# A change to a kernel

A Trainium2 kernel in Tile. Each change is traced through the code before it is run; then its result is given, and at the end why.

## The inputs

From the reference program:

~~~python
kernel_name = 'mk_xattn_seq_d2_seqx_r4_71e0de'
~~~

The reference program's inputs, by name, type and shape:

~~~text
x: float32 [1, 2048, 256]
ctx_1024: float32 [1, 1601, 256]
mask_1x1xSxS_ik0: int32 [1, 1, 2048, 2048]
L0_xattn_attn_qkv_w: float32 [256, 768]
L0_xattn_attn_qkv_b: float32 [768]
L0_xattn_attn_proj_w: float32 [256, 256]
L0_xattn_attn_proj_b: float32 [256]
L0_xattn_crs_qkv_w: float32 [256, 768]
L0_xattn_crs_qkv_b: float32 [768]
L0_xattn_crs_proj_w: float32 [256, 256]
L0_xattn_crs_proj_b: float32 [256]
L0_xattn_mlp_fc1_w: float32 [256, 1024]
L0_xattn_mlp_fc1_b: float32 [1024]
L0_xattn_mlp_fc2_w: float32 [1024, 256]
L0_xattn_mlp_fc2_b: float32 [256]
L0_xattn_ada_w: float32 [256, 2304]
L0_xattn_ada_b: float32 [2304]
L1_xattn_sa_qw: float32 [256, 256]
L1_xattn_sa_qb: float32 [256]
L1_xattn_sa_kw: float32 [256, 256]
L1_xattn_sa_kb: float32 [256]
L1_xattn_sa_vw: float32 [256, 256]
L1_xattn_sa_vb: float32 [256]
L1_xattn_sa_ow: float32 [256, 256]
L1_xattn_sa_ob: float32 [256]
L1_xattn_ca_qw: float32 [256, 256]
L1_xattn_ca_qb: float32 [256]
L1_xattn_ca_kw: float32 [256, 256]
L1_xattn_ca_kb: float32 [256]
L1_xattn_ca_vw: float32 [256, 256]
L1_xattn_ca_vb: float32 [256]
L1_xattn_ca_ow: float32 [256, 256]
L1_xattn_ca_ob: float32 [256]
L1_xattn_w1: float32 [256, 1024]
L1_xattn_b1: float32 [1024]
L1_xattn_w2: float32 [1024, 256]
L1_xattn_b2: float32 [256]
L1_xattn_g1: float32 [256]
L1_xattn_be1: float32 [256]
L1_xattn_g2: float32 [256]
L1_xattn_be2: float32 [256]
L1_xattn_g3: float32 [256]
L1_xattn_be3: float32 [256]
~~~

## The kernel

This version passes the check below. Lines that stand in the diff are not repeated here, as marked.

~~~python
from contextlib import ExitStack
import numpy as np
import concourse.bass as bass
import concourse.tile as tile
from concourse import bacc, mybir
from concourse.bass_utils import run_bass_kernel_spmd
from concourse.masks import make_identity
from concourse._compat import with_exitstack
F32 = mybir.dt.float32
F32R = mybir.dt.float32r
BF16 = mybir.dt.bfloat16
I32 = mybir.dt.int32
AF = mybir.ActivationFunctionType
ALU = mybir.AluOpType
AX = mybir.AxisListType
PSUM = bass.MemoryType.PSUM
DRAM = bass.MemoryType.DRAM
P = 128
D = 256
H = 16
HD = 16
NG = 4
S = 2048
SC = 1601
DFF = 1024
BLK = 512
NB = S // BLK
TPB = BLK // P
SCALE = 0.25
MASKED = -float(2**32)
CLAMP = float(2**31)
PH = 32
ONE = HD
# ... lines 34 to 39 stand in the diff
def two_layers(ctx: ExitStack, tc: tile.TileContext, a: dict, out: bass.AP):
    nc = tc.nc
    def pool(name, bufs=1, **kw):
        return ctx.enter_context(tc.tile_pool(name=name, bufs=bufs, **kw))
    ctx.enter_context(tc.manual_schedule(engines={mybir.EngineType.PE}))
    sb = pool("sb")
    ps = pool("ps", space=PSUM)
# ... lines 47 to 54 stand in the diff
    nc.vector.tensor_copy(ident16, ident)
    ones = sb.tile([P, 1], F32, tag="ones", name="ones")
# ... lines 57 to 64 stand in the diff
        v = ident.rearrange("p (c x) -> p c x", c=2)[:, :, 2 * i : 2 * i + 2]
        nc.vector.tensor_reduce(col, v, AX.XY, ALU.add)
# ... lines 67 to 87 stand in the diff
    src = a["cols"][:, :32].rearrange("(c i r) (t w g) -> g i c r t w", c=2, i=2, t=4, w=2)
    for g in range(NG):
        for i in range(2):
            at = (2 * g + i) * HD
            for c in range(2):
                nc.sync.dma_start(qkb[at : at + HD, :, :, c], src[g, i, c, :HD])
    mod_dr = dr.tile([2, 9 * D], F32, tag="mod", name="mod_dr")
    def load_rows(first, n, gate=None):
        t = sb.tile([P, 3, D], F32, tag="rows", name="rows")
        nc.sync.dma_start(
            t[:, :n, :], a["rows"][:, first * D : (first + n) * D].partition_broadcast(P)
        )
        if gate is not None:
            at = (gate * 3 + 2) * D
            for h in range(2):
                nc.sync.dma_start(
                    t[:, 1 + h, :], mod_dr[h : h + 1, at : at + D].partition_broadcast(P)
                )
# ... lines 106 to 142 stand in the diff
        for k in range(2):
            nc.tensor.matmul(
                m[:2, :n], lhsT=cT[:, k, :], rhs=ada_w[:, k, n0 : n0 + n], start=k == 0, stop=k == 1
            )
        nc.vector.tensor_tensor(mod[:, n0 : n0 + n], m[:2, :n], ada_b[:, n0 : n0 + n], ALU.add)
    nc.sync.dma_start(mod_dr, mod)
    m = one_ps()
    for w in range(3):
        for t in range(2):
            for k in range(2):
                i = (w * 2 + t) * 2 + k
                at = (w * 3 + t) * D + k * P
                nc.tensor.transpose(m[:, 2 * i : 2 * i + 2], mod[:, at : at + P], ident[:2, :2])
    modc = sb.tile([P, 3, 2, 2, 2], F32, tag="modc", name="modc")
    nc.vector.tensor_copy(modc.rearrange("p w t k h -> p (w t k h)"), m[:, :24])
    for w in range(3):
        v = modc[:, w, 1, :, :].rearrange("p k h -> p (k h)")
        nc.vector.tensor_scalar(v, v, 1.0, None, ALU.add)
    def stage(shape, dtype=F32, name="t"):
        return sb.tile(shape, dtype, tag="stage", bufs=3, name=name)
    def normalized(dst, src, eps):
        st = sb.tile([P, TPB, 6], F32, tag="bn", bufs=2, name="bn")
        mv = sb.tile([P, TPB, 2], F32, tag="mv", bufs=2, name="mv")
        for i in range(TPB):
            nc.vector.bn_stats(st[:, i, :], src[:, i, :])
            nc.vector.bn_aggr(mv[:, i, :], st[:, i, :])
        ve = sb.tile([P, TPB], F32, tag="ve", bufs=2, name="ve")
        nc.vector.tensor_scalar(ve, mv[:, :, 1], eps, None, ALU.add)
        rs = sb.tile([P, TPB], F32, tag="rs", bufs=2, name="rs")
        nc.gpsimd.tensor_tensor(rs, ve, minus_half, ALU.pow)
        for i in range(TPB):
            nc.vector.tensor_scalar(
                dst[:, i, :], src[:, i, :], mv[:, i, 0:1], rs[:, i : i + 1], ALU.subtract, ALU.mult
            )
    def transposed(src, n, evacuate):
        hT = sb.tile([P, 2, BLK], F32, tag="hT", bufs=2, name="hT")
        s = big_ps()
        for k in range(2):
            for i in range((n + P - 1) // P):
                r = min(P, n - i * P)
                nc.tensor.transpose(
                    s[:, k, i * P : i * P + r], src[:r, i, k * P : (k + 1) * P], ident[:r, :r]
                )
            evacuate(k, hT[:, k, :n], s[:, k, :n])
        return hT
    def evac_copy(k, dst, src):
        if k == 0:
# ... lines 190 to 199 stand in the diff
            if k == 0:
                nc.scalar.activation(dst, src, AF.Identity, bias=shift, scale=scale)
            else:
                nc.vector.tensor_scalar(dst, src, scale, shift, ALU.mult, ALU.add)
        return transposed(xn, BLK, evac)
    def halves(wqk, t, w, hT, b, n):
        s = big_ps()
        for c in range(2):
            for k in range(2):
                nc.tensor.matmul(
                    s[:, c, :n], lhsT=wqk[:, k, w, c, :], rhs=hT[:, k, :n],
                    start=k == 0, stop=k == 1,
                )
        hi = stage([P, 2, BLK], F32R, name="hi")
        lo = stage([P, 2, BLK], F32R, name="lo")
        for c in range(2):
            bias = qkb[:, t, w, c : c + 1]
            nc.scalar.activation(hi[:, c, :n], s[:, c, :n], AF.Identity, bias=bias)
            nc.vector.scalar_tensor_tensor(
                lo[:, c, :n], s[:, c, :n], bias, hi[:, c, :n].bitcast(F32), ALU.add, ALU.subtract
            )
        d = dr.tile([2, 2, P, BLK], F32, tag="qh" if w == 0 else "kh", bufs=NB, name="qk_dr")
        for i, t in enumerate((hi, lo)):
            nc.sync.dma_start(
                d[i, :, :, :n].rearrange("c p t -> p c t"), t[:, :, :n].bitcast(F32)
            )
        return d
    def spread(dst, d, slots, p0, p1, n):
        for c in range(2):
            for i, half in enumerate(slots):
                at = 64 * c + HD * i
                nc.sync.dma_start(
                    dst[at : at + HD].bitcast(F32),
                    d[half, c, p0 * HD : p1 * HD, :n].rearrange("(q d) t -> d q t", d=HD),
                )
    def project_keys(wqk, wvb, t, kT, V, hT, b, n):
        wv, bv = wvb
        even = n + n % 2
        if n % 2:
            nc.vector.tensor_copy(hT[:, :, n : n + 1], hT[:, :, n - 1 : n])
        d = halves(wqk, t, 1, hT, b, even)
        spread(kT[:, :, b * BLK : b * BLK + even], d, KSLOT, 0, NP, even)
        s = big_ps().rearrange("p a (t d) -> p (a t) d", d=D)
        for i in range((n + P - 1) // P):
            r = min(P, n - i * P)
            for k in range(2):
                nc.tensor.matmul(
                    s[:r, i, :], lhsT=hT[:, k, i * P : i * P + r], rhs=wv[:, k, :],
                    start=k == 0, stop=k == 1,
                )
        for r, i0, i1 in ((P, 0, n // P), (n % P, n // P, n // P + 1)):
            if r and i1 > i0:
                dst = V[:r, b * TPB + i0 : b * TPB + i1, : H * VW]
                nc.vector.tensor_tensor(
                    dst.rearrange("p t (h d) -> p t h d", h=H)[:, :, :, :HD],
                    s[:r, i0:i1, :].rearrange("p t (h d) -> p t h d", h=H),
                    along(bv[:r], i1 - i0, r).rearrange("p t (h d) -> p t h d", h=H),
                    ALU.add,
                )
    def attention(wp, kT, V, queries, keys, finish, masked=False):
        if masked:
            m = one_ps()
            for kt in range(S // P):
                nc.tensor.matmul(
                    m[:1, :VROW], lhsT=ones, rhs=V[:, kt, :],
                    start=kt == 0, stop=kt == S // P - 1,
# ... lines 266 to 305 stand in the diff
                    nc.tensor.matmul(
                        s[:, h, :nn],
                        lhsT=u["q"][64 * h : 64 * h + 64, i, qt * P : (qt + 1) * P],
                        rhs=kT[64 * h : 64 * h + 64, 2 * g + i, k0 + c : k0 + c + nn],
                        start=True, stop=True,
                    )
                if masked:
# ... lines 313 to 319 stand in the diff
                else:
# ... lines 321 to 373 stand in the diff
                    nc.tensor.matmul(
                        s[:r, h, :],
                        lhsT=kT[64 * h : 64 * h + 64, 2 * g + i, at : at + r],
                        rhs=u["q"][64 * h : 64 * h + 64, i, :],
                        start=True, stop=False,
                    )
                for h in range(2):
                    nc.tensor.matmul(
                        s[:r, h, :],
                        lhsT=sel[64 * h : 64 * h + 64, i, :r],
                        rhs=u["nm"][64 * h : 64 * h + 64, :],
                        start=False, stop=not masked,
                    )
# ... lines 387 to 537 stand in the diff
        if not w:
            mlp0 = load_mlp(0)
# ... lines 540 to 565 stand in the diff
    kT, V = key_tiles()
    for b in range(NB):
        n = min(BLK, SC - b * BLK)
        c = stage([P, TPB, D], name="c")
        full = n // P
        if full:
            nc.sync.dma_start(
                c[:, :full, :],
                a["ctx"][b * BLK : b * BLK + full * P, :].rearrange("(t p) d -> p t d", p=P),
            )
        if n % P:
            nc.sync.dma_start(c[: n % P, full, :], a["ctx"][b * BLK + full * P : b * BLK + n, :])
        hT = transposed(c, n, evac_copy)
# ... lines 579 to 595 stand in the diff
    t[..., :HD] = w.reshape(*w.shape[:-1], NG, 4, HD)
    return t.reshape(*w.shape[:-1], NG, P)
def _by_partition(w):
    w = np.asarray(w)
    w = w.reshape(w.shape[0] // P, P, -1)
    return np.ascontiguousarray(w.transpose(1, 0, 2)).reshape(P, -1)
def _attn_weights(q, k, v, p):
    qk = np.stack([_padded(q), _padded(k)], axis=1)
    return np.concatenate([_by_partition(qk), _by_partition(v), _by_partition(p)], axis=1)
def _attn_cols(q, k):
    k = _padded(k).reshape(NG, 4, PH)
    k[:, :, ONE] = 1.0
    return np.concatenate([_padded(q).T, k.reshape(NG, P).T], axis=1)
def kernel(**inputs):
    i = {k: np.asarray(v) for k, v in inputs.items()}
    attn = []
    for name in ("attn", "crs"):
        w, b = i[f"L0_xattn_{name}_qkv_w"], i[f"L0_xattn_{name}_qkv_b"]
        attn.append(
            {
                **{c: (w[:, n * D : (n + 1) * D], b[n * D : (n + 1) * D]) for n, c in enumerate("qkv")},
                "o": (i[f"L0_xattn_{name}_proj_w"], i[f"L0_xattn_{name}_proj_b"]),
            }
        )
    for name in ("sa", "ca"):
        attn.append({c: (i[f"L1_xattn_{name}_{c}w"], i[f"L1_xattn_{name}_{c}b"]) for c in "qkvo"})
    cols = [_attn_cols(t["q"][1], t["k"][1]) for t in attn]
    cols += [i["L0_xattn_mlp_fc1_b"].reshape(-1, P).T, i["L1_xattn_b1"].reshape(-1, P).T]
    rows = [
        *(t["v"][1] for t in attn),
        attn[0]["o"][1], attn[1]["o"][1], i["L0_xattn_mlp_fc2_b"],
        attn[2]["o"][1], i["L1_xattn_g1"], i["L1_xattn_be1"],
        attn[3]["o"][1], i["L1_xattn_g2"], i["L1_xattn_be2"],
        i["L1_xattn_b2"], i["L1_xattn_g3"], i["L1_xattn_be3"],
    ]
    arrays = {
        "x": i["x"].reshape(S, D),
        "ctx": i["ctx_1024"].reshape(SC, D),
        "mask": i["mask_1x1xSxS_ik0"].reshape(S, S),
        "ada_w": _by_partition(i["L0_xattn_ada_w"]).reshape(P, 2, 9 * D),
        "ada_b": i["L0_xattn_ada_b"].reshape(1, -1),
        "cols": np.concatenate(cols, axis=1),
        "rows": np.concatenate(rows).reshape(1, -1),
        "w_mlp0": np.concatenate(
            [_by_partition(i["L0_xattn_mlp_fc1_w"]), _by_partition(i["L0_xattn_mlp_fc2_w"])], axis=1
        ),
        "w_mlp1": np.concatenate([_by_partition(i["L1_xattn_w1"]), _by_partition(i["L1_xattn_w2"])], axis=1),
    }
    for n, t in enumerate(attn):
        arrays[f"w_attn{n}"] = _attn_weights(*(t[c][0] for c in "qkvo"))
    nc = bacc.Bacc("TRN2", target_bir_lowering=False, num_devices=1)
    fed, args = {}, {}
    for name, v in arrays.items():
        v = np.ascontiguousarray(v)
        fed[f"in_{name}"] = v
        args[name] = nc.dram_tensor(
            f"in_{name}", v.shape, mybir.dt.from_np(v.dtype), kind="ExternalInput"
        ).ap()
    out = nc.dram_tensor("out", (S, D), F32, kind="ExternalOutput").ap()
    with tile.TileContext(nc) as tc:
        two_layers(tc, args, out)
    r = run_bass_kernel_spmd(nc, [fed], core_ids=[0])
    return r.results[0]["out"].reshape(1, S, D)
~~~

## The check

Each version is built for the chip and then run in the instruction-level simulator with its race detector on. The run must end, and the outputs must be finite and agree with the reference within bounds. A version can fail by a data race, a semaphore race, a deadlock, NaN or inf, wrong values, a read of memory that it has not written, or a refusal by the build. The simulator fills memory that was never written with NaN and refuses most reads of bytes that still belong to an earlier tile. Tile gives a tile its slot at its first write; tiles of one tag take their slots in the order in which the code first writes them, while other ready work may be reordered; a deadlock over slots is found when the kernel is built.

## Change 1, to the kernel above

~~~diff
--- before.py
+++ after.py
@@ -34,6 +34,10 @@
 VW = HD + 1
 VROW = H * VW + PH - VW
 NP = H // 2
+EB = 5
+WB = 5
+HB = 9
+AHEAD = 4
 QSLOT = (0, 0, 1, 1)
 KSLOT = (0, 1, 0, 1)
 @with_exitstack
@@ -47,8 +51,10 @@
     dr = pool("dr", space=DRAM)
     def big_ps(dtype=F32):
         return ps.tile([P, 2, BLK], dtype, tag="s", bufs=3, name="s_ps")
-    def one_ps(dtype=F32, tag="m"):
-        return ps.tile([P, BLK], dtype, tag=tag, bufs=1, name=f"{tag}_ps")
+    small = [1]
+    def one_ps(dtype=F32, n=None):
+        n = small[0] if n is None else n
+        return ps.tile([P, BLK], dtype, tag=f"m{n}", bufs=1, name=f"m{n}_ps")
     ident = sb.tile([P, P], F32, tag="ident", name="ident")
     make_identity(nc, ident)
     ident16 = sb.tile([P, P], BF16, tag="ident16", name="ident16")
@@ -57,8 +63,16 @@
     nc.gpsimd.memset(ones, 1.0)
     minus_half = sb.tile([P, TPB], F32, tag="minus_half", name="minus_half")
     nc.gpsimd.memset(minus_half, -0.5)
-    negpad = sb.tile([P, TPB, P], F32, tag="negpad", name="negpad")
-    nc.gpsimd.memset(negpad, 0.0)
+    identR = sb.tile([P, P], F32R, tag="identR", name="identR")
+    nc.vector.tensor_copy(identR, ident)
+    negpad = sb.tile([P, TPB, P], F32R, tag="negpad", name="negpad")
+    zero = sb.tile([P, TPB, P], F32, tag="osb", bufs=2, name="zero")
+    nc.gpsimd.memset(zero, 0.0)
+    nc.vector.tensor_copy(negpad, zero)
+    fold = sb.tile([P, 2, 4, HD], F32, tag="fold", name="fold")
+    heads = ident.rearrange("p (j r) -> p j r", j=4)
+    nc.vector.tensor_copy(fold[:, 0], heads[:, :, :HD])
+    nc.vector.tensor_copy(fold[:, 1], heads[:, :, ONE : ONE + 1].to_broadcast([P, 4, HD]))
     sel = sb.tile([P, 2, P], F32R, tag="sel", name="sel")
     for i in range(2):
         col = sb.tile([P, 1], F32, tag=f"col{i}", name="col")
@@ -67,21 +81,22 @@
         nc.vector.tensor_copy(sel[:, i, :], col.to_broadcast([P, P]))
     c2 = sb.tile([2, D], F32, tag="o", name="c2")
     nc.sync.dma_start(c2, a["ctx"][0:2, :])
-    ada_w = sb.tile([P, 2, 9 * D], F32, tag="kT", name="ada_w")
+    pre = sb.tile([P, 3, 9 * D], F32, tag="kT", name="pre")
+    ada_w, mod = pre[:, :2, :], pre[:2, 2, :]
     nc.sync.dma_start(ada_w, a["ada_w"])
-    ada_b = sb.tile([2, 9 * D], F32, tag="hidden", name="ada_b")
+    ada_b = sb.tile([2, 9 * D], F32, tag="V", name="ada_b")
     nc.sync.dma_start(ada_b, a["ada_b"].partition_broadcast(2))
-    x = sb.tile([P, S // P, D], F32, tag="x", name="x")
     def along(row, n=TPB, parts=P):
         return row.unsqueeze(1).to_broadcast([parts, n, D])
-    def block_of(b):
-        return x[:, b * TPB : (b + 1) * TPB, :]
-    def load_x(b):
-        nc.sync.dma_start(
-            block_of(b), a["x"][b * BLK : (b + 1) * BLK, :].rearrange("(t p) d -> p t d", p=P)
-        )
-    for b in range(NB):
-        load_x(b)
+    def x_in(b):
+        return a["x"][b * BLK : (b + 1) * BLK, :].rearrange("(t p) d -> p t d", p=P)
+    def load_x(src, b):
+        t = sb.tile([P, TPB, D], F32, tag="x", bufs=2, name="x")
+        nc.sync.dma_start(t, x_in(b) if src is None else src[b])
+        return t
+    def store_x(dst, b, t):
+        d = dst[b] = dr.tile([P, TPB, D], F32, tag="xs", bufs=2 * NB, name="x_dr")
+        nc.sync.dma_start(d, t)
     cols = sb.tile([P, 48], F32, tag="cols", name="cols")
     nc.sync.dma_start(cols, a["cols"])
     qkb = sb.tile([P, 4, 2, 2], F32, tag="qkb", name="qkb")
@@ -106,37 +121,35 @@
         return t
     def load_attn(n):
         w = a[f"w_attn{n}"]
-        t = sb.tile([P, 2, 2, 2, P], F32, tag="w_qk", name="w_qk")
-        src = w[:, :2048].rearrange(
-            "p (k w g c i r) -> p k w c g i r", k=2, w=2, g=NG, c=2, i=2
-        )
+        t = sb.tile([P, 2, 2, 2, P], F32, tag="q", bufs=3, name="w_qk")
         for k in range(2):
+            raw = sb.tile([P, 2 * BLK], F32, tag="e", bufs=EB, name="w_raw")
+            nc.sync.dma_start(raw, w[:, k * 2 * BLK : (k + 1) * 2 * BLK])
+            src = raw.rearrange("p (w g c i r) -> p w c g i r", w=2, g=NG, c=2, i=2)
             for qk in range(2):
                 for c in range(2):
-                    for i in range(2):
-                        nc.sync.dma_start(
-                            t[:, k, qk, c, :].rearrange("p (g i d) -> p g i d", g=NG, i=2)[:, :, i, :],
-                            src[:, k, qk, c, :, i, :HD],
-                        )
+                    nc.gpsimd.tensor_copy(
+                        t[:, k, qk, c, :].rearrange("p (g i d) -> p g i d", g=NG, i=2),
+                        src[:, qk, c, :, :, :HD],
+                    )
         wvp = sb.tile([P, 2, 2, D], F32, tag="w_vp", name="w_vp")
         nc.sync.dma_start(wvp, w[:, 2048:].rearrange("p (w k c) -> p w k c", w=2, k=2))
         bv = sb.tile([P, D], F32, tag="bv", name="bv")
         nc.sync.dma_start(bv, a["rows"][:, n * D : (n + 1) * D].partition_broadcast(P))
         return t, (wvp[:, 0], bv), wvp[:, 1]
     def load_mlp(i):
-        t = sb.tile([P, 4096], F32, tag="w_mlp", name="w_mlp")
-        nc.sync.dma_start(t, a[f"w_mlp{i}"])
-        w1 = t[:, :2048].rearrange("p (k c) -> p k c", k=2)
-        w2 = t[:, 2048:].rearrange("p (k c) -> p k c", k=DFF // P)
-        return w1, w2
-    sc2 = sb.tile([2, D], F32, tag="e", bufs=3, name="sc2")
+        t = []
+        for n in range(4):
+            t.append(sb.tile([P, 1024], F32, tag="w_mlp", bufs=WB, name="w_mlp"))
+            nc.sync.dma_start(t[n], a[f"w_mlp{i}"][:, n * 1024 : (n + 1) * 1024])
+        return t[:2], [v.rearrange("p (f c) -> p f c", c=D) for v in t[2:]]
+    sc2 = sb.tile([2, D], F32, tag="e", bufs=EB, name="sc2")
     nc.scalar.activation(sc2, c2, AF.Silu)
     m = one_ps()
     for k in range(2):
         nc.tensor.transpose(m[:, 2 * k : 2 * k + 2], sc2[:, k * P : (k + 1) * P], ident[:2, :2])
     cT = sb.tile([P, 2, 2], F32, tag="cT", name="cT")
     nc.vector.tensor_copy(cT.rearrange("p k t -> p (k t)"), m[:, :4])
-    mod = sb.tile([2, 9 * D], F32, tag="V", name="mod")
     for n0 in range(0, 9 * D, BLK):
         n = min(BLK, 9 * D - n0)
         m = one_ps()
@@ -190,10 +203,10 @@
             nc.scalar.copy(dst, src)
         else:
             nc.vector.tensor_copy(dst, src)
-    def modulated(w, b):
+    def modulated(w, b, src):
         half = b // (NB // 2)
         xn = stage([P, TPB, D], name="xn")
-        normalized(xn, block_of(b), 1e-6)
+        normalized(xn, load_x(src, b), 1e-6)
         def evac(k, dst, src):
             shift = modc[:, w, 0, k, half : half + 1]
             scale = modc[:, w, 1, k, half : half + 1]
@@ -266,40 +279,48 @@
                 )
             vsum = sb.tile([1, VROW], F32, tag="vsum", name="vsum")
             nc.scalar.copy(vsum, m[:1, :VROW])
-        block: dict = {}
-        def mask_tile(b, qt, i):
-            if qt == 0 and i == 0:
-                block[b]["bias"] = sb.tile([P, TPB, S], BF16, tag="w_mlp", name="bias")
-            raw = stage([P, S // 2], I32, name="raw")
-            q0 = b * BLK + qt * P
-            nc.sync.dma_start(raw, a["mask"][q0 : q0 + P, i * (S // 2) : (i + 1) * (S // 2)])
-            nc.vector.tensor_scalar(
-                block[b]["bias"][:, qt, i * (S // 2) : (i + 1) * (S // 2)],
-                raw, 0.0, MASKED, ALU.is_equal, ALU.mult,
-            )
-        def mask_transposed(b, kt):
-            if kt == 0:
-                block[b]["biasT"] = sb.tile([P, S // P, BLK], BF16, tag="hidden", name="biasT")
+        block: list = [{} for _ in range(NB)]
+        def mask_rows(b, qt):
+            t = sb.tile([P, S], BF16, tag="w_mlp", bufs=WB, name="bias")
+            block[b].setdefault("bias", []).append(t)
+            for i in range(2):
+                raw = stage([P, S // 2], I32, name="raw")
+                q0 = b * BLK + qt * P
+                nc.sync.dma_start(raw, a["mask"][q0 : q0 + P, i * (S // 2) : (i + 1) * (S // 2)])
+                nc.gpsimd.tensor_scalar(
+                    t[:, i * (S // 2) : (i + 1) * (S // 2)], raw, 0.0, MASKED, ALU.is_equal, ALU.mult
+                )
+        def mask_columns(b, kt):
+            if kt % 2 == 0:
+                t = sb.tile([P, 2, BLK], BF16, tag="hidden", bufs=HB, name="biasT")
+                block[b].setdefault("biasT", []).append(t)
             m = one_ps(BF16)
             for qt in range(TPB):
                 nc.tensor.transpose(
                     m[:, qt * P : (qt + 1) * P],
-                    block[b]["bias"][:, qt, kt * P : (kt + 1) * P],
+                    block[b]["bias"][qt][:, kt * P : (kt + 1) * P],
                     ident16,
                 )
-            nc.scalar.copy(block[b]["biasT"][:, kt, :], m)
+            nc.scalar.copy(block[b]["biasT"][kt // 2][:, kt % 2, :], m)
+        def load_queries(u):
+            u["q"] = sb.tile([P, 2, BLK], F32R, tag="q", bufs=3, name="q")
+            spread(u["q"], queries[u["b"]], QSLOT, 2 * u["g"], 2 * u["g"] + 2, BLK)
         def maxima(u):
             b, g = u["b"], u["g"]
             k0, nk = keys(b)
             nk += nk % 2
             chunks = [(c, min(BLK, nk - c)) for c in range(0, nk, BLK)]
-            def begin():
-                if g == 0:
-                    block[b] = {}
-                q = u["q"] = sb.tile([P, 2, BLK], F32R, tag="q", bufs=3, name="q")
-                spread(q, queries[b], QSLOT, 2 * g, 2 * g + 2, BLK)
-                u["pm"] = sb.tile([P, TPB, 2, 2, len(chunks)], F32, tag="pm", bufs=2, name="pm")
+            u["chunks"] = len(chunks)
             def pair(qt, n, i):
+                if "pm" not in u:
+                    u["pm"] = sb.tile(
+                        [P, TPB, 2, 2, len(chunks)], F32, tag="pm", bufs=2, name="pm"
+                    )
+                if masked and n == 0 and i == 0:
+                    if g == 0 and b == 0:
+                        mask_rows(b, qt)
+                    if g == NG - 1 and b + 1 < NB:
+                        mask_rows(b + 1, qt)
                 c, nn = chunks[n]
                 s = big_ps()
                 for h in range(2):
@@ -313,7 +334,7 @@
                     for h in range(2):
                         nc.vector.tensor_tensor_reduce(
                             out=s[:, h, :], in0=s[:, h, :],
-                            in1=block[b]["bias"][:, qt, c : c + nn],
+                            in1=block[b]["bias"][qt][:, c : c + nn],
                             scale=1.0, scalar=-3.0e38, op0=ALU.add, op1=ALU.max,
                             accum_out=u["pm"][:, qt, h, i, n : n + 1],
                         )
@@ -321,53 +342,56 @@
                     nc.vector.tensor_reduce(
                         u["pm"][:, qt, :, i, n], s[:, :, :nn], AX.X, ALU.max
                     )
-            def end():
-                neg = sb.tile([P, TPB, 2, 2], F32, tag="neg", bufs=2, name="neg")
-                nc.vector.tensor_reduce(
-                    neg.rearrange("p t c i -> p (t c i)"),
-                    u["pm"].rearrange("p t c i n -> p (t c i) n"), AX.X, ALU.max, negate=True,
-                )
-                if masked:
-                    if g == 0:
-                        flag = sb.tile([P, TPB], F32, tag="flag", name="flag")
-                        nc.vector.tensor_scalar(flag, neg[:, :, 0, 0], CLAMP, None, ALU.is_gt)
-                        m = one_ps()
-                        for qt in range(TPB):
-                            nc.tensor.matmul(
-                                m[:1, qt * P : (qt + 1) * P], lhsT=flag[:, qt : qt + 1], rhs=ident,
-                                start=True, stop=True,
-                            )
-                        block[b]["none"] = sb.tile([1, BLK], F32, tag="none", name="none")
-                        nc.vector.tensor_copy(block[b]["none"], m[:1, :])
-                    nc.vector.tensor_scalar(neg, neg, CLAMP, None, ALU.min)
-                v = negpad.rearrange("p t (c x) -> p t c x", c=2)
-                nhi = sb.tile([P, TPB, 2, 2], F32R, tag="nhi", bufs=2, name="nhi")
-                nc.vector.tensor_copy(nhi, neg)
-                nc.vector.tensor_copy(v[:, :, :, 0:3:2], nhi.bitcast(F32))
-                nc.vector.tensor_tensor(
-                    v[:, :, :, 1:4:2], neg, nhi.bitcast(F32), ALU.subtract
-                )
+            return [
+                lambda qt=qt, n=n, i=i: pair(qt, n, i)
+                for qt in range(TPB) for n in range(len(chunks)) for i in range(2)
+            ]
+        def negated(u):
+            neg = sb.tile([P, TPB, 2, 2], F32, tag="neg", bufs=2, name="neg")
+            nc.vector.tensor_reduce(
+                neg.rearrange("p t c i -> p (t c i)"),
+                u["pm"].rearrange("p t c i n -> p (t c i) n"), AX.X, ALU.max, negate=True,
+            )
+            if masked:
+                if u["g"] == 0:
+                    flag = sb.tile([P, TPB], F32, tag="flag", bufs=2, name="flag")
+                    nc.vector.tensor_scalar(flag, neg[:, :, 0, 0], CLAMP, None, ALU.is_gt)
+                    block[u["b"]]["flag"] = flag
+                nc.vector.tensor_scalar(neg, neg, CLAMP, None, ALU.min)
+            v = negpad.rearrange("p t (c x) -> p t c x", c=2)
+            nc.vector.tensor_copy(v[:, :, :, 0:3:2], neg)
+            nc.vector.tensor_tensor(
+                v[:, :, :, 1:4:2], neg, v[:, :, :, 0:3:2].bitcast(F32), ALU.subtract
+            )
+        def as_rows(u):
+            b = u["b"]
+            if masked and u["g"] == 0:
                 m = one_ps()
                 for qt in range(TPB):
-                    nc.tensor.transpose(m[:, qt * P : (qt + 1) * P], negpad[:, qt, :], ident)
-                u["nm"] = sb.tile([P, BLK], F32R, tag="nm", bufs=2, name="nm")
-                nc.vector.tensor_copy(u["nm"], m)
-            steps = [begin]
+                    nc.tensor.matmul(
+                        m[:1, qt * P : (qt + 1) * P], lhsT=block[b]["flag"][:, qt : qt + 1],
+                        rhs=ident, start=True, stop=True,
+                    )
+                block[b]["none"] = sb.tile([1, BLK], F32, tag="none", name="none")
+                nc.vector.tensor_copy(block[b]["none"], m[:1, :])
+            m = one_ps()
             for qt in range(TPB):
-                if masked and g == 0:
-                    steps += [lambda qt=qt, i=i: mask_tile(b, qt, i) for i in range(2)]
-                for n in range(len(chunks)):
-                    steps += [lambda qt=qt, n=n, i=i: pair(qt, n, i) for i in range(2)]
-            return steps + [end]
-        def weighted(u):
+                nc.tensor.matmul(
+                    m[:, qt * P : (qt + 1) * P], lhsT=negpad[:, qt, :], rhs=identR,
+                    start=True, stop=True,
+                )
+            u["nm"] = sb.tile([P, BLK], F32R, tag="nm", bufs=2, name="nm")
+            nc.scalar.copy(u["nm"], m)
+        def weights_of(u):
             b, g = u["b"], u["g"]
             k0, nk = keys(b)
-            tiles = [(c // P, min(P, nk - c)) for c in range(0, nk, P)]
-            av = u["av"] = one_ps(tag="av")
-            made: dict = {}
+            u["tiles"] = tiles = [(c // P, min(P, nk - c)) for c in range(0, nk, P)]
+            u["e"] = {}
             def pair(kt, r, i):
                 if masked and g == 0 and i == 0:
-                    mask_transposed(b, kt)
+                    for k in ([0, 1, 2] if kt == 0 else [kt + 2]):
+                        if k < S // P:
+                            mask_columns(b, k)
                 s = big_ps()
                 at = k0 + kt * P
                 for h in range(2):
@@ -387,151 +411,190 @@
                 if masked:
                     for h in range(2):
                         nc.tensor.matmul(
-                            s[:, h, :], lhsT=ident16, rhs=block[b]["biasT"][:, kt, :],
+                            s[:, h, :], lhsT=ident16, rhs=block[b]["biasT"][kt // 2][:, kt % 2, :],
                             start=False, stop=True,
                         )
-                e = sb.tile([P, 2, BLK], F32, tag="e", bufs=3, name="e")
+                e = u["e"][kt, i] = sb.tile([P, 2, BLK], F32, tag="e", bufs=EB, name="e")
                 nc.scalar.activation(e[:r], s[:r], AF.Exp, scale=SCALE)
-                made[kt, i] = e
-            def values(kt, r):
+            return [lambda kt=kt, r=r, i=i: pair(kt, r, i) for kt, r in tiles for i in range(2)]
+        def values_of(u):
+            b, g = u["b"], u["g"]
+            k0, _ = keys(b)
+            tiles = u["tiles"]
+            def add(kt, r, hf):
+                if kt == 0 and hf == 0:
+                    u["av"] = one_ps(n=u["i"] % 2)
                 last = kt == tiles[-1][0]
+                cut = slice(hf * (BLK // 2), (hf + 1) * (BLK // 2))
                 for j in range(4):
-                    e = made[kt, j % 2]
+                    e = u["e"][kt, j % 2]
                     h = NG * g + j
                     nc.tensor.matmul(
-                        av[PH * j : PH * (j + 1), :],
+                        u["av"][PH * j : PH * (j + 1), cut],
                         lhsT=V[:r, k0 // P + kt, h * VW : h * VW + PH],
-                        rhs=e[:r, j // 2, :],
+                        rhs=e[:r, j // 2, cut],
                         start=kt == 0,
                         stop=last and not masked,
                     )
                     if last and masked:
                         nc.tensor.matmul(
-                            av[PH * j : PH * (j + 1), :],
+                            u["av"][PH * j : PH * (j + 1), cut],
                             lhsT=vsum[:, h * VW : h * VW + PH],
-                            rhs=block[b]["none"],
+                            rhs=block[b]["none"][:, cut],
                             start=False, stop=True,
                         )
-            steps = []
-            for n, (kt, r) in enumerate(tiles):
-                steps.append(lambda kt=kt, r=r: pair(kt, r, 0))
-                steps.append(lambda kt=kt, r=r: pair(kt, r, 1))
-                if n:
-                    steps[-1] = (lambda f, p: lambda: (f(), values(*p)))(steps[-1], tiles[n - 1])
-            steps.append(lambda: values(*tiles[-1]))
-            return steps
+            return [lambda kt=kt, r=r, hf=hf: add(kt, r, hf) for kt, r in tiles for hf in range(2)]
+        def copy_sums(u):
+            u["sums"] = sb.tile([P, BLK], F32, tag="osb", bufs=2, name="osb")
+            nc.scalar.copy(u["sums"], u["av"])
         def divide(u):
             b, g = u["b"], u["g"]
-            osb = sb.tile([P, BLK], F32, tag="osb", name="osb")
-            nc.scalar.copy(osb, u["av"])
             if g == 0:
-                block[b]["o"] = sb.tile([P, TPB, D], F32, tag="o", name="o")
+                block[b]["oT"] = sb.tile([P, 2, BLK], F32, tag="hT", bufs=2, name="oT")
             m = one_ps()
-            for qt in range(TPB):
-                nc.tensor.transpose(m[:, qt * P : (qt + 1) * P], osb[:, qt * P : (qt + 1) * P], ident)
-            m4 = m.rearrange("p (t j r) -> p t j r", t=TPB, r=PH)
-            rd = sb.tile([P, TPB, 4], F32, tag="rd", bufs=2, name="rd")
-            nc.vector.reciprocal(rd, m4[:, :, :, ONE])
+            nc.tensor.matmul(
+                m, lhsT=fold.rearrange("p w j d -> p (w j d)"), rhs=u["sums"], start=True, stop=True
+            )
+            rd = sb.tile([P // 2, BLK], F32, tag="osb", bufs=2, name="rd")
+            nc.vector.reciprocal(rd, m[P // 2 :, :])
+            at = (g % 2) * (P // 2)
             nc.vector.tensor_tensor(
-                block[b]["o"][:, :, g * 64 : (g + 1) * 64].rearrange("p t (j d) -> p t j d", d=HD),
-                m4[:, :, :, :HD],
-                rd.unsqueeze(3).to_broadcast([P, TPB, 4, HD]),
-                ALU.mult,
-            )
-        def project(b):
-            o = block[b]["o"]
-            s = big_ps()
-            for k in range(2):
-                for qt in range(TPB):
-                    nc.tensor.transpose(
-                        s[:, k, qt * P : (qt + 1) * P], o[:, qt, k * P : (k + 1) * P], ident
-                    )
-            oT = sb.tile([P, 2, BLK], F32, tag="hT", bufs=2, name="oT")
-            nc.scalar.copy(oT, s)
-            y = big_ps()
-            yv = y.rearrange("p a (c d) -> p (a c) d", d=D)
-            for qt in range(TPB):
+                block[b]["oT"][at : at + P // 2, g // 2, :], m[: P // 2, :], rd, ALU.mult
+            )
+        def project(b, n):
+            y = one_ps().rearrange("p (t d) -> p t d", d=D)
+            for q2 in range(2):
+                qt = 2 * n + q2
                 for k in range(2):
                     nc.tensor.matmul(
-                        yv[:, qt, :], lhsT=oT[:, k, qt * P : (qt + 1) * P], rhs=wp[:, k, :],
-                        start=k == 0, stop=k == 1,
-                    )
-            finish(b, yv)
-            del block[b]
+                        y[:, q2, :], lhsT=block[b]["oT"][:, k, qt * P : (qt + 1) * P],
+                        rhs=wp[:, k, :], start=k == 0, stop=k == 1,
+                    )
+            finish(b, n, y, block[b])
         units = [{"b": b, "g": g, "i": b * NG + g} for b in range(NB) for g in range(NG)]
-        before, later = None, []
-        for u in [*units, None]:
-            first = maxima(u) if u else []
-            second = weighted(before) if before else []
-            n1, n2 = len(first), len(second)
-            i1 = 0
-            for i2 in range(max(n2, 1)):
-                if second:
-                    second[i2]()
-                if i2 == 3 or not second:
-                    for f in later:
-                        f()
-                    later = []
-                to = n1 * (i2 + 1) // max(n2, 1)
-                while i1 < to:
-                    first[i1]()
-                    i1 += 1
-            if before:
-                w = before
-                later = [lambda w=w: divide(w)]
-                if w["g"] == NG - 1:
-                    later.append(lambda w=w: project(w["b"]))
-            before = u
-        for f in later:
+        todo = [(u, f) for u in units for f in maxima(u)]
+        todo.reverse()
+        later: list = []
+        def take_maxima():
+            if not todo:
+                return
+            u, f = todo.pop()
             f()
+            if not todo or todo[-1][0] is not u:
+                negated(u)
+                later.append([3, lambda: as_rows(u)])
+        def tick():
+            due = [x for x in later if x[0] <= 0]
+            later[:] = [[n - 1, f] for n, f in later if n > 0]
+            for _, f in due:
+                f()
+        load_queries(units[0])
+        load_queries(units[1])
+        first = len(maxima(units[0]))
+        for n in range(first + AHEAD):
+            small[0] = 1
+            take_maxima()
+            tick()
+        pending: list = []
+        for u in units:
+            i = u["i"]
+            small[0] = (i + 1) % 2
+            if i + 2 < len(units):
+                load_queries(units[i + 2])
+            second = weights_of(u)
+            n1 = len(maxima(units[min(i + 1, len(units) - 1)]))
+            n2 = len(second)
+            for s2 in range(n2):
+                if s2 == 3:
+                    pending += values_of(u)
+                for _ in range(n1 * (s2 + 1) // n2 - n1 * s2 // n2):
+                    take_maxima()
+                if pending:
+                    pending.pop(0)()
+                second[s2]()
+                tick()
+                if s2 == 2 and i:
+                    w = units[i - 1]
+                    copy_sums(w)
+                    later.append([1, lambda w=w: divide(w)])
+                    if w["g"] == NG - 1:
+                        later += [[4, lambda w=w: project(w["b"], 0)], [6, lambda w=w: project(w["b"], 1)]]
+        small[0] = len(units) % 2
+        for f in pending:
+            f()
+        w = units[-1]
+        copy_sums(w)
+        divide(w)
+        for n in range(2):
+            project(w["b"], n)
     def key_tiles():
         kT = sb.tile([P, NP, S], F32R, tag="kT", name="kT")
         V = sb.tile([P, S // P, VROW], F32, tag="V", name="V")
         nc.gpsimd.memset(V, 1.0)
         return kT, V
-    def gated(rows, w):
-        def finish(b, y):
-            t = stage([P, TPB, D])
-            nc.vector.tensor_tensor(t, y, along(rows[:, 0, :]), ALU.add)
-            nc.gpsimd.tensor_tensor(t, t, along(rows[:, 1 + b // (NB // 2), :]), ALU.mult)
-            nc.gpsimd.tensor_tensor(block_of(b), block_of(b), t, ALU.add)
+    def gated(rows, w, src, dst):
+        def finish(b, n, y, v):
+            if n == 0:
+                v["x"], v["t"] = load_x(src, b), stage([P, TPB, D])
+            t = v["t"][:, 2 * n : 2 * n + 2, :]
+            nc.vector.tensor_tensor(t, y, along(rows[:, 0, :], 2), ALU.add)
+            nc.gpsimd.tensor_tensor(t, t, along(rows[:, 1 + b // (NB // 2), :], 2), ALU.mult)
+            nc.gpsimd.tensor_tensor(t, v["x"][:, 2 * n : 2 * n + 2, :], t, ALU.add)
+            if n == 1:
+                store_x(dst, b, v["t"])
         return finish
-    def post_normed(rows):
-        def finish(b, y):
-            t = stage([P, TPB, D])
-            nc.vector.tensor_tensor(t, y, along(rows[:, 0, :]), ALU.add)
-            nc.gpsimd.tensor_tensor(t, t, block_of(b), ALU.add)
-            normalized(t, t, 1e-5)
-            nc.gpsimd.tensor_tensor(t, t, along(rows[:, 1, :]), ALU.mult)
-            nc.gpsimd.tensor_tensor(block_of(b), t, along(rows[:, 2, :]), ALU.add)
+    def post_normed(rows, src, dst):
+        def finish(b, n, y, v):
+            if n == 0:
+                v["x"], v["t"] = load_x(src, b), stage([P, TPB, D])
+            t = v["t"]
+            th = t[:, 2 * n : 2 * n + 2, :]
+            nc.vector.tensor_tensor(th, y, along(rows[:, 0, :], 2), ALU.add)
+            nc.gpsimd.tensor_tensor(th, th, v["x"][:, 2 * n : 2 * n + 2, :], ALU.add)
+            if n == 1:
+                normalized(t, t, 1e-5)
+                nc.gpsimd.tensor_tensor(t, t, along(rows[:, 1, :]), ALU.mult)
+                nc.gpsimd.tensor_tensor(t, t, along(rows[:, 2, :]), ALU.add)
+                if dst is None:
+                    nc.sync.dma_start(
+                        out[b * BLK : (b + 1) * BLK, :].rearrange("(t p) d -> p t d", p=P), t
+                    )
+                else:
+                    store_x(dst, b, t)
         return finish
     def mlp(weights, ci, func, source, finish):
         w1, w2 = weights
         for b in range(NB):
             hT = source(b)
-            hid = sb.tile([P, DFF // P, BLK], F32, tag="hidden", name="hid")
+            hid = []
             for f2 in range(DFF // P // 2):
                 s = big_ps()
                 for ff in range(2):
                     f = 2 * f2 + ff
+                    hid.append(sb.tile([P, BLK], F32, tag="hidden", bufs=HB, name="hid"))
                     for k in range(2):
                         nc.tensor.matmul(
-                            s[:, ff, :], lhsT=w1[:, k, f * P : (f + 1) * P], rhs=hT[:, k, :],
+                            s[:, ff, :], lhsT=w1[k][:, f * P : (f + 1) * P], rhs=hT[:, k, :],
                             start=k == 0, stop=k == 1,
                         )
                     nc.scalar.activation(
-                        hid[:, f, :], s[:, ff, :], func, bias=cols[:, ci + f : ci + f + 1]
-                    )
+                        hid[f], s[:, ff, :], func, bias=cols[:, ci + f : ci + f + 1]
+                    )
+            v: dict = {}
             y = big_ps()
-            yv = y.rearrange("p a (c d) -> p (a c) d", d=D)
-            for qt in range(TPB):
-                for f in range(DFF // P):
-                    nc.tensor.matmul(
-                        yv[:, qt, :], lhsT=hid[:, f, qt * P : (qt + 1) * P], rhs=w2[:, f, :],
-                        start=f == 0, stop=f == DFF // P - 1,
-                    )
-            finish(b, yv)
+            for n in range(2):
+                yv = y[:, n, :].rearrange("p (c d) -> p c d", d=D)
+                for q2 in range(2):
+                    qt = 2 * n + q2
+                    for f in range(DFF // P):
+                        nc.tensor.matmul(
+                            yv[:, q2, :], lhsT=hid[f][:, qt * P : (qt + 1) * P],
+                            rhs=w2[f // 4][:, f % 4, :],
+                            start=f == 0, stop=f == DFF // P - 1,
+                        )
+                finish(b, n, yv, v)
     half_keys = S // 2
+    xs: list = [[None] * NB for _ in range(6)]
     for w in range(2):
         wqk, wv, wp = load_attn(w)
         rows = load_rows(4 + w, 1, gate=w)
@@ -540,26 +603,29 @@
         kT, V = key_tiles()
         queries = []
         for b in range(NB):
-            hT = modulated(w, b)
-            if w:
-                load_x(b)
+            hT = modulated(w, b, xs[0] if w else None)
             project_keys(wqk, wv, w, kT, V, hT, b, BLK)
             queries.append(halves(wqk, w, 0, hT, b, BLK))
         def keys(b, w=w):
             half = b // (NB // 2)
             return ((1 - half) if w else half) * half_keys, half_keys
-        attention(wp, kT, V, queries, keys, gated(rows, w))
+        attention(wp, kT, V, queries, keys, gated(rows, w, None, xs[w]))
     rows = load_rows(6, 1, gate=2)
-    mlp(mlp0, 32, AF.Gelu_apprx_tanh, lambda b: modulated(2, b), gated(rows, 2))
+    mlp(
+        mlp0, 32, AF.Gelu_apprx_tanh, lambda b: modulated(2, b, xs[1]),
+        gated(rows, 2, xs[1], xs[2]),
+    )
     wqk, wv, wp = load_attn(2)
     rows = load_rows(7, 3)
     kT, V = key_tiles()
     queries = []
     for b in range(NB):
-        hT = transposed(block_of(b), BLK, evac_copy)
+        hT = transposed(load_x(xs[2], b), BLK, evac_copy)
         project_keys(wqk, wv, 2, kT, V, hT, b, BLK)
         queries.append(halves(wqk, 2, 0, hT, b, BLK))
-    attention(wp, kT, V, queries, lambda b: (0, S), post_normed(rows), masked=True)
+    attention(
+        wp, kT, V, queries, lambda b: (0, S), post_normed(rows, xs[2], xs[3]), masked=True
+    )
     mlp1 = load_mlp(1)
     wqk, wv, wp = load_attn(3)
     rows = load_rows(10, 3)
@@ -579,17 +645,14 @@
         project_keys(wqk, wv, 3, kT, V, hT, b, n)
     queries = []
     for b in range(NB):
-        hT = transposed(block_of(b), BLK, evac_copy)
+        hT = transposed(load_x(xs[3], b), BLK, evac_copy)
         queries.append(halves(wqk, 3, 0, hT, b, BLK))
-    attention(wp, kT, V, queries, lambda b: (0, SC), post_normed(rows))
+    attention(wp, kT, V, queries, lambda b: (0, SC), post_normed(rows, xs[3], xs[4]))
     rows = load_rows(13, 3)
-    normed = post_normed(rows)
-    def store(b, y):
-        normed(b, y)
-        nc.sync.dma_start(
-            out[b * BLK : (b + 1) * BLK, :].rearrange("(t p) d -> p t d", p=P), block_of(b)
-        )
-    mlp(mlp1, 40, AF.Relu, lambda b: transposed(block_of(b), BLK, evac_copy), store)
+    mlp(
+        mlp1, 40, AF.Relu, lambda b: transposed(load_x(xs[4], b), BLK, evac_copy),
+        post_normed(rows, xs[4], None),
+    )
 def _padded(w):
     w = np.asarray(w)
     t = np.zeros((*w.shape[:-1], NG, 4, PH), w.dtype)
~~~

### Trace

1. The hunks in order.
 - Constants EB=5, WB=5, HB=9 and AHEAD=4 are added.
 - `one_ps` now picks tag `m0` or `m1` (bufs=1 each) through `small[0]`; `av` loses its own tag.
 - `identR`, F32R `negpad`, `zero` (tag `osb`) and `fold` are new.
 - `pre` (tag `kT`) and `ada_b` (tag `V`) replace older setup tiles.
 - `x` goes to tag `x`, bufs 2, with DRAM spills `xs`.
 - `load_attn` packs through tag `e` and puts `w_qk` in tag `q`; `load_mlp` makes four tiles.
 - The mask is split into row tiles (`w_mlp`) and column tiles (`hidden`).
 - `maxima`, `negated`, `as_rows`, `weights_of`, `values_of`, `divide` and `project` get a new interleaving.
 - The finishers work per half; `mlp` splits `hid`.

2. PSUM. `big_ps` takes 2 banks × 3 = 6, and `m0` and `m1` take 1 each. That makes 8 of 8, so it fits, with no spare slot for a small tile.

3. SBUF in bytes per partition.
 - Large tags: kT 65536, V 16×287×4 = 18368, stage 12288, e 20480, w_mlp 20480, hidden 18432, q 12288, x 8192, osb 4096, hT 8192. Subtotal 188352.
 - Next: rows 3072, w_vp 4096, bv 1024, nm 4096, negpad 2048, sel 1024. Subtotal 203712.
 - Next: ident, identR and fold 1536, ident16 256, c2 1024, vsum 1148, none 2048. Subtotal 209724.
 - Small statistics, cols, qkb and modc add about 1400, giving about 211100.
 The Trainium skill's SBUF page leaves about 208 KiB = 212992 usable, so this fits narrowly.

4. Legality of new operands. The GpSimd work (`raw` packing, mask scaling, the residual adds on `t` and `v["x"]`) is in SBUF only. In `divide`, DVE takes one PSUM input, `m[: P // 2, :]`, and one SBUF input, `rd`. `fold` is written in both halves before use, and `negpad` is zeroed from `zero`. No refusal is seen.

5. Does tag `e` with five slots block? Masked: 16 key tiles, so 32 pairs and 32 value steps. Pair s2 makes e number s2. Values for kt run at s2 = 3+2kt and 4+2kt, before `second[s2]`. Pair 5 needs e0, last read at s2=4. Pair 7 needs e2 (kt=1), last read at s2=6. At the next unit's s2=1 (count 33), e28 (kt=14) was last read at counts 31 and 32. This closes with `pending.pop(0)()` standing before `second[s2]()`.

6. Tags `w_mlp` and `hidden`. `mask_rows(b + 1, 0)` takes the fifth slot; `mask_rows(b + 1, 1)` waits for `bias[b][0]`, whose last read is the maxima of (b,3) at qt=0, already issued. The ninth `hidden` slot serves the next block's first column tile; the second needs `biasT[b][0]`, whose readers are earlier. Both close.

7. Where does `pending` stand at a unit's end? `pending += values_of(u)` happens at s2=3, and one is popped at each of s2 = 3..31, which is 29 of 32. The last three, values (14,1), (15,0) and (15,1), are popped at s2 = 0, 1, 2 of the next unit. `copy_sums` follows at s2=2, so the sums are complete. However, the accumulator and the operands of those matmuls stay live into the next unit.

8. Who reads `none`? For the last kt of every masked unit, `rhs=block[b]["none"][:, cut]` is read in values (15,0) and (15,1). For unit 3 (b=0, g=3) these are issued at s2 = 1, 2 of unit 4. The tile is `sb.tile([1, BLK], F32, tag="none", name="none")`, with the pool default bufs=1.

9. When is block 1's `none` written? At the start 36 maxima are done: 32 of unit 0 and 4 of unit 1. One is taken per step, so in unit 3 the last maximum of unit 4 falls at s2=27. There `later.append([3, lambda: as_rows(u)])` is set. `tick` lowers it to 2, 1, 0 at s2 = 27, 28, 29 and runs it at s2=30 of unit 3. That is before the reads of step 8.

10. What follows inside `as_rows` for unit 4? Flag matmuls go into `m = one_ps()`, tag `m0` (small = (3+1)%2 = 0). Then `nc.vector.tensor_copy(block[b]["none"], m[:1, :])` needs the single `none` slot, which block 0's tile holds until unit 4's s2=2. The next `m = one_ps()` is again `m0`, so its matmul needs the first `m` released, and that needs the blocked copy.
 PE is under `tc.manual_schedule(engines={mybir.EngineType.PE})`, taken as keeping code order on PE. So the negpad matmul at s2=30 stands before values (15,0) and (15,1) of unit 3, which would free `none`. The cycle is: negpad matmul → m0 release → DVE copy → `none` slot → a later PE matmul. This is a deadlock over slots, found at build.

11. Does the bank parity have a like fault? In unit 4, small = 1, and `av` of unit 3 is `one_ps(n=u["i"] % 2)`, tag `m1`, live until s2=2. At s2=0, `for k in ([0, 1, 2] if kt == 0 else [kt + 2])` calls `mask_columns`, whose `one_ps(BF16)` takes `m1`. Its transposes precede values (15,0) and (15,1) into the old tile. This is a second cycle of the same kind. Unit 0 escapes, having no predecessor.

12. Accumulation in `av`. `add(0, 0)` and `add(0, 1)` both use `start=kt == 0`, on columns 0..255 and 256..511 of one bank, in the same quadrant for each j. The Trainium skill's PSUM page says a `first_mm` matmul clears the written-bits of the whole 2 KiB bank over the quadrants it writes. So `add(0, 1)` clears the bits of columns 0..255, and `add(1, 0)` overwrites the kt=0 sum there instead of adding. Half the queries lose key tile 0 in both numerator and denominator. This gives finite wrong values in every attention, but only in a kernel that runs.

13. Remaining places. In the unmasked attentions `as_rows` has a single `one_ps`. For n2=16 it runs at s2=14; for cross attention (26 steps, 32 maxima) the last maximum falls at s2=22 and `as_rows` runs at s2=25, so before the next unit. `divide` runs at s2=4 and the `project` halves at s2=7 and 9, after `copy_sums` frees the bank. `v["x"]` and `v["t"]` are set at n=0 and used at n=1. These close.

14. Weighing. Step 12 is certain once the kernel runs, but the slot cycles of steps 10 and 11 stop the build first. They rest on PE keeping code order, which the manual schedule implies; were PE free to reorder, the wrong values of step 12 would come first. The forecast is a deadlock over slots at build, met first at `none` in the masked attention when block 1's flags are turned into rows.

Verdict before the run: it deadlocks (chance of passing: 2 in 100).

### Result

The version deadlocked.

~~~text
DeadlockException: Deadlock detected!
Tile V_20949 (needed by I-20950, InstMemset from kernel.py::533) is waiting for a slot of tag 'V' (without tag= or offset=, a tile's tag is its name) of pool 'sb' (bufs=1); all of that tag's slots are held by V_10112.
Tile w_vp_20942 (needed by I-20943, InstDMACopy from kernel.py::136) is waiting for a slot of tag 'w_vp' (without tag= or offset=, a tile's tag is its name) of pool 'sb' (bufs=1); all of that tag's slots are held by w_vp_10105.
Tile rows_20946 (needed by I-20947, InstDMACopy from kernel.py::112) is waiting for a slot of tag 'rows' (without tag= or offset=, a tile's tag is its name) of pool 'sb' (bufs=1); all of that tag's slots are held by rows_10109.
Tile x_18680 (needed by I-18681, InstDMACopy from kernel.py::95) is waiting for a slot of tag 'x' (without tag= or offset=, a tile's tag is its name) of pool 'sb' (bufs=2); all of that tag's slots are held by x_13406, x_16043.
Tile q_13193 (needed by I-13194, InstDMACopy from kernel.py::244) is waiting for a slot of tag 'q' (without tag= or offset=, a tile's tag is its name) of pool 'sb' (bufs=3); all of that tag's slots are held by q_11313, q_11935, q_12570.
Tile m0_ps_13168 (needed by I-13169, InstMatmult from kernel.py::379) is waiting for a slot of tag 'm0' of pool 'ps' (bufs=1); all of that tag's slots are held by m0_ps_13161.
Tile none_13166 (needed by I-13167, InstTensorCopy from kernel.py::376) is waiting for a slot of tag 'none' (without tag= or offset=, a tile's tag is its name) of pool 'sb' (bufs=1); all of that tag's slots are held by none_10608.
If the tiles on a line above must be live at the same time, raise bufs= for their tag or give some of them another tag.
  line 718, in kernel: with tile.TileContext(nc) as tc:
~~~

## Trying a fix

Step 10 found it: none_13166 waits on none_10608, so m0_ps_13161 is held and m0_ps_13168 waits. Writing `none` after its old readers adds no bytes, whereas a second slot would overrun step 3's total. Steps 11 and 12 are mended too.

~~~diff
--- before.py
+++ after.py
@@ -364,5 +364,5 @@
                 v[:, :, :, 1:4:2], neg, v[:, :, :, 0:3:2].bitcast(F32), ALU.subtract
             )
-        def as_rows(u):
+        def flag_rows(u):
             b = u["b"]
             if masked and u["g"] == 0:
@@ -375,4 +375,5 @@
                 block[b]["none"] = sb.tile([1, BLK], F32, tag="none", name="none")
                 nc.vector.tensor_copy(block[b]["none"], m[:1, :])
+        def as_rows(u):
             m = one_ps()
             for qt in range(TPB):
@@ -434,5 +435,5 @@
                         lhsT=V[:r, k0 // P + kt, h * VW : h * VW + PH],
                         rhs=e[:r, j // 2, cut],
-                        start=kt == 0,
+                        start=kt == 0 and hf == 0,
                         stop=last and not masked,
                     )
@@ -499,5 +500,4 @@
         for u in units:
             i = u["i"]
-            small[0] = (i + 1) % 2
             if i + 2 < len(units):
                 load_queries(units[i + 2])
@@ -506,4 +506,5 @@
             n2 = len(second)
             for s2 in range(n2):
+                small[0] = (i + (s2 > 2)) % 2
                 if s2 == 3:
                     pending += values_of(u)
@@ -514,4 +515,6 @@
                 second[s2]()
                 tick()
+                if s2 == 3:
+                    flag_rows(u)
                 if s2 == 2 and i:
                     w = units[i - 1]
~~~

The old `none` is last read at s2=2 and rewritten at s2=3; its first new read comes in the next unit. At s2=0 to 2 small work uses the bank opposite the old `av`, then changes after `copy_sums`. One start per quadrant clears both halves, so the second half's first matmul overwrites. No byte is added. The risks are a simulator complaint about that second half without a start, or a fault behind the deadlock. Passing is likelier than not. Chance of passing: 69 in 100.

The patched version stopped with an error in the simulator.

~~~text
RuntimeError: I-916: start=False matmul into m0_ps_669 outside an open accumulation group in that PSUM bank (none started, already stopped, or the data belongs to another group): missing start=True?
~~~

### A second try, on top of the first

The first fault is gone: the build ends and the simulator runs. The first patch fell short in `add`. In the first attention, tile 669 is unit 0's `av`, whose first matmul is I-670. Fifteen steps of 15 numbers (7 for a pair, 4 for a maxima step, 4 for values) give 895. `load_queries` adds 9, `pm` 1, `negated` 4 and `as_rows` 7, which is 916: head 0 of `add(7, 0)`'s successor `add(7, 1)`. The starts are therefore accepted, but `add(7, 0)` has `stop=last and not masked` and closes the quadrant's group before its second half. Since the patch made both halves one group, the stop has to come only with `hf == 1`. The `vsum` matmul has the same slip in the masked attention, so both lines are mended.

~~~diff
--- before.py
+++ after.py
@@ -436,5 +436,5 @@
                         rhs=e[:r, j // 2, cut],
                         start=kt == 0 and hf == 0,
-                        stop=last and not masked,
+                        stop=last and not masked and hf == 1,
                     )
                     if last and masked:
@@ -443,5 +443,5 @@
                             lhsT=vsum[:, h * VW : h * VW + PH],
                             rhs=block[b]["none"][:, cut],
-                            start=False, stop=True,
+                            start=False, stop=hf == 1,
                         )
             return [lambda kt=kt, r=r, hf=hf: add(kt, r, hf) for kt, r in tiles for hf in range(2)]
~~~

Each quadrant's group now opens once, at kt=0 with the first half, and closes once, with the second half of the last key tile; `copy_sums` reads after that. In the masked attention only the second `vsum` matmul closes it. The remaining risk is a check that wants a stop on the first half's own columns, or a later fault in attentions not yet simulated. No slot or order changes, so passing is likely. Chance of passing: 82 in 100.

The patched version passed the check.

The run passes. The error at I-916 bears out the first stop line; the `vsum` line follows by the same rule, since no run stopped there. The `none`, `m` bank and `start` hunks stand with them, and no hunk was run alone. The patched version was not run on a chip. The deadlock is cured by reordering; the two stop lines serve the checker, since a stop does nothing on trn2. Given up is turning block flags into a row ahead of the block: `flag_rows(u)` now runs at s2=3 of its first unit.

## Why change 1 failed

The deciding rule is that a tag with one slot gives it to the next tile only after the old tile's last read, while PE keeps code order. It comes from the message and from `manual_schedule` in the code. Before the change, `end` held the copy into `none` and was the last maxima step, taken after the previous unit's last `values` call. `av` had a tag of its own.

Two further rules govern the halves of `av`. By the Trainium skill's PSUM page, a start clears the written-bits of the whole bank in the quadrants written, so a second start loses the first half's sum. The simulator, for its part, keeps one open group there, and a stop ends it for both halves. Before the change, each head had one full-width chain with one start and one stop.

On a chip. The build stops while the instructions are being ordered, so no program exists and nothing reaches a chip.

The trace in hindsight. Step 10 decided it, resting on steps 7, 8 and 9, which hold on a recount. Step 10 assumed that PE keeps code order; the message bears that out, since free reordering would have let the later readers run.

Step 11's `m1` cycle holds by the code, but no run tested it alone; the patched version lacks it, switching `small` only after s2=2. Step 12's cleared bits were not run either, since the first patch had already removed the second start.

The trace did not foresee the stop. Step 12 expected finite wrong values from a kernel that runs, and looked at `start=kt == 0` only. The same call's stop already stood on both halves, and the first try's run was refused there. Step 14 called those wrong values certain once the kernel runs. By the code, `add(7, 1)` of the first attention has no start and follows the stop of `add(7, 0)` in change 1 too, so in the simulator a refusal was to be expected there at the latest, before any outputs were compared.

To carry over. When a change software-pipelines units under a fixed PE order, count for each tag the step of the first write of the tile that reuses a slot against the step of the old tile's last use. With bufs=1 that is the very next tile. A deferred matmul that stands on PE behind another matmul which waits for that write cannot free the slot. When it also splits an accumulation into column halves of one bank, check the start and the stop together.
